# A change to a kernel

A Trainium2 kernel in raw Bass. Each change is traced through the code before it is run; then its result is given, and at the end why.

## The inputs

From the reference program:

~~~python
kernel_name = 'mk_conv_preact_d4_conv_nchw64_r2_ce2bee'
~~~

The reference program's inputs, by name, type and shape:

~~~text
x: float32 [4, 32, 96, 96]
L0_conv_w_qkv: float32 [96, 32]
L0_conv_rel_h: float32 [1, 14, 1, 4]
L0_conv_rel_w: float32 [1, 1, 14, 4]
L1_conv_offset_w: float32 [18, 32, 3, 3]
L1_conv_offset_b: float32 [18]
L1_conv_mask_w: float32 [9, 32, 3, 3]
L1_conv_mask_b: float32 [9]
L1_conv_dcn_w: float32 [32, 32, 3, 3]
L2_conv_w1: float32 [32, 32, 16, 16, 2]
L2_conv_w2: float32 [32, 32, 16, 16, 2]
L2_conv_lin1_w: float32 [1024, 128]
L2_conv_lin1_b: float32 [128]
L2_conv_lin2_w: float32 [128, 32]
L2_conv_lin2_b: float32 [32]
L3_conv_w_hidden: float32 [192, 32, 1, 1]
L3_conv_b_hidden: float32 [192]
L3_conv_w_dw: float32 [192, 1, 3, 3]
L3_conv_b_dw: float32 [192]
L3_conv_w_out: float32 [32, 64, 1, 1]
L3_conv_b_out: float32 [32]
~~~

## The kernel

This version passes the check below. Parts that the changes do not touch are left out, as marked.

~~~python
from contextlib import ExitStack, contextmanager
import numpy as np
import concourse.bass as bass
from concourse import mybir
F=mybir.dt.float32; ALU=mybir.AluOpType; ACT=mybir.ActivationFunctionType; AX=mybir.AxisListType
B, C, H, W = 4, 32, 96, 96
P = B * C
NPIX = H * W
ds = bass.ds
XPARTS = 6
@contextmanager
def when(eng, flag):
# ... lines 13 to 17 left out
def stage_norm(nc, name, x_sb, xpad, pad, far=None, x_dram=None, loads=(), zeroed=None, blocks=()):
    wide = xpad.shape[2]
    with ExitStack() as ctx:
# ... lines 21 to 42 left out
        def _(sp):
            with when(sp, far):
                if x_dram is not None:
                    for k in range(XPARTS):
                        part = slice(k * NPIX // XPARTS, (k + 1) * NPIX // XPARTS)
# ... lines 48 to 86 left out
BLK, HALO, HEADS = 8, 3, 4
# ... lines 88 to 104 left out
def stage_attention(nc, x_dram, x_sb, wqkvT, rel, halves, headmask, ident_d, q_dram, v_dram):
# ... lines 106 to 109 left out
    with ExitStack() as outer:
        sb = lambda n, s, dt=F: outer.enter_context(nc.sbuf_tensor("at_" + n, s, dt))
# ... lines 112 to 116 left out
        half = sb("half", [P, 2])
        hm = sb("hm", [P, HEADS])
        ident = sb("ident", [P, P])
# ... lines 120 to 122 left out
        with ExitStack() as ctx:
            sem = lambda n: ctx.enter_context(nc.semaphore("ap_" + n))
# ... lines 125 to 178 left out
            def _(pe):
# ... lines 180 to 198 left out
                pixels = xp[:, :, :].rearrange("p r c -> p (r c)")
# ... lines 200 to 206 left out
        with ExitStack() as ctx:
            sem = lambda n: ctx.enter_context(nc.semaphore("at_" + n))
            sbc = lambda n, s, dt=F: ctx.enter_context(nc.sbuf_tensor("at_" + n, s, dt))
# ... lines 210 to 229 left out
            def rows(eng, step):
# ... lines 231 to 295 left out
            def _(dve):
# ... lines 297 to 308 left out
                def residual(w, gy, x):
                    y0, x0 = corner(gy, x)
                    xv = x_sb[:, :].rearrange("p (h w) -> p h w", h=H)[:, ds(y0, BLK), ds(x0, BLK)]
# ... lines 312 to 335 left out
            def _(act):
# ... lines 337 to 341 left out
                def exps(w, p, s):
                    wait(act, max_ready, w, 2, p + 1)
                    wait(act, pt_ready, w, B, 2 * p + 2 - 2 * B)
                    for b in range(2):
                        for j in range(2):
                            nc.scalar.activation(probs[s][p][:, b, j, :], sc[p][:, b, NK * j:NK * j + NK], ACT.Exp,
                                                 bias=nmx[s][:, 2 * p + b, j:j + 1], accum_out=sums[s][:, 2 * p + b, j:j + 1]).then_inc(exp_done, 1)
# ... lines 349 to 411 left out
def host_consts():
    p = np.arange(P)
    return dict(
        halves=np.stack([(p % D < D // 2), (p % D >= D // 2)], 1).astype(np.float32),
        headmask=((p % C)[:, None] // D == np.arange(HEADS)[None]).astype(np.float32),
        ident=np.eye(P, dtype=np.float32))
I32 = mybir.dt.int32
U32 = mybir.dt.uint32
TAPS = 9
TR = 8
NSTRIP, TPS = H // TR, TR * W // P
UNITS = TPS * B
EDGE = 2
TY, TX = H + 2 * EDGE, 112
TROWS = TY - 1
ENTRY = 4 * C
GROWS = 9
RING = 4
def stage_deform_far(nc, x_sb, convw, biasr, coord, base_ix, dcn, ident_d, xn_d, table, x_save, far):
# ... lines 431 to 439 left out
    with ExitStack() as outer:
        sb = lambda n, s, dt=F: outer.enter_context(nc.sbuf_tensor("df_" + n, s, dt))
        ident = sb("ident", [P, P])
        wc = sb("wc", [3 * C, 3, 27])
        wd = sb("wd", [P, TAPS, C])
        base = sb("base", [P, UNITS, 2, TAPS])
        bias = sb("bias", [P, 27])
        ixb = sb("ixb", [P, UNITS, TAPS])
        with ExitStack() as ctx:
            xp = ctx.enter_context(nc.sbuf_tensor("df_xp", [P, TY, TX], F))
            stage_norm(nc, "gnf", x_sb, xp, EDGE, far)
            sem = lambda n: ctx.enter_context(nc.semaphore("dt_" + n))
            rows = [ctx.enter_context(nc.sbuf_tensor(f"dt_rows{i}", [P, GROWS + 1, TX], F)) for i in range(2)]
            stage = [ctx.enter_context(nc.sbuf_tensor(f"dt_stage{i}", [TX, GROWS, B, 2, C], F)) for i in range(2)]
            zeros = ctx.enter_context(nc.sbuf_tensor("dt_zeros", [1, 64], F))
# ... lines 455 to 548 left out
        with ExitStack() as ctx:
            sem = lambda n: ctx.enter_context(nc.semaphore("df_" + n))
            sbc = lambda n, s, dt=F: ctx.enter_context(nc.sbuf_tensor("df_" + n, s, dt))
            psum = lambda n, s: ctx.enter_context(nc.psum_tensor("df_" + n, s, F))
# ... lines 553 to 565 left out
            cps = [psum(f"cps{i}", [P, 512]) for i in range(2)]
            tps = psum("tps", [P, 3, 512])
            ops = [psum(f"ops{i}", [P, 512]) for i in range(2)]
# ... lines 569 to 572 left out
            weighted, turned, turned_sb, mixed, added = sem("weighted"), sem("turned"), sem("turned_sb"), sem("mixed"), sem("added")
# ... lines 574 to 598 left out
            def _(pe):
                with when(pe, far):
# ... lines 601 to 617 left out
                    def mix(s, u):
# ... lines 619 to 668 left out
            def _(dve):
                with when(dve, far):
                    STEPS = 13
                    def coords(s, i):
# ... lines 673 to 679 left out
                        for h in range(2):
                            u0 = 12 * h
                            conv = cps[h][:, 0:324].rearrange("p (u o) -> p u o", u=12)
                            nc.vector.tensor_tensor(pos[:, u0:u0 + 12, :, :].rearrange("p u a k -> p u (a k)"), conv[:, :, 0:18],
                                                    base[:, u0:u0 + 12, :, :].rearrange("p u a k -> p u (a k)"), ALU.add).then_inc(conv_read, 1)
                            nc.vector.tensor_tensor(logit[:, u0:u0 + 12, :], conv[:, :, 18:27],
                                                    bias[:, 18:27].unsqueeze(1).broadcast_to([P, 12, 9]), ALU.add).then_inc(conv_read, 1)
                        wait(dve, conv_read, s, 4, 4)
                        nc.vector.tensor_scalar(base[:, :, 0, :], base[:, :, 0, :], float(TR), None, ALU.add).then_inc(logit_ready, 1)
# ... lines 689 to 704 left out
                    def strip(s, i, first, last):
# ... lines 706 to 708 left out
                        for u in range(UNITS):
                            wait(dve, gathered[u % RING], s, 16 * TAPS * (UNITS // RING), 16 * TAPS * (u // RING + 1))
                            nc.vector.tensor_tensor(gat[u % RING][:, :, :, :], gat[u % RING][:, :, :, :],
                                                    wt[i][:, u, :, :].unsqueeze(3).broadcast_to([P, TAPS, 4, C]), ALU.mult).then_inc(weighted, 1)
# ... lines 713 to 715 left out
                    def residual(s, t):
                        wait(dve, mixed, s, UNITS, B * t + B)
                        xv = x_sb[:, ds(s * (TR * W) + P * t, P)]
                        nc.vector.tensor_tensor(xv, xv, ops[t % 2][:, 0:P], ALU.add).then_inc(added, 1)
                    coords(0, 0)
                    strips(dve, strip)
def host_l1(ow, ob, mw, mb, dw):
    wk = np.concatenate([ow[0::2], ow[1::2], mw], 0)
    convw = np.ascontiguousarray(wk.transpose(3, 1, 2, 0).reshape(3 * C, 3, 27))
    bias = np.tile(np.concatenate([ob[0::2], ob[1::2], mb]), (P, 1))
    dcn = np.tile(dw.reshape(C, C, 9).transpose(1, 2, 0), (4, 1, 1))
    p = np.arange(P)
    k = np.arange(9)
    u = np.arange(UNITS)
    px = P * (u // B)[None, :] + p[:, None]
    r, c = px // W, px % W
    coord = np.zeros((P, UNITS, 2, 9), np.float32)
    coord[:, :, 0, :] = r[:, :, None] - 1 + (k // 3)[None, None]
    coord[:, :, 1, :] = c[:, :, None] - 1 + (k % 3)[None, None]
    ixb = np.zeros((P, UNITS, 9), np.float32)
    ixb[:] = (1 + (u % B) * TROWS * TX + EDGE * TX + EDGE)[None, :, None]
    return dict(convw=convw, bias=np.ascontiguousarray(bias), coord=coord, ixb=ixb, dcn=np.ascontiguousarray(dcn))
F16 = mybir.dt.float16
# ... lines 739 to 764 stand in the diff
        var_ready = ctx.enter_context(nc.semaphore(name + "_var_ready"))
        root_ready = ctx.enter_context(nc.semaphore(name + "_root_ready"))
        step_done = ctx.enter_context(nc.semaphore(name + "_step_done"))
        const_in = ctx.enter_context(nc.semaphore(name + "_const_in"))
        block = ctx.enter_context(nc.Block())
        mean, var, std, rstd, t = (agg[:, k:k + 1] for k in range(5))
        @block.sync
        def _(sp):
            for to, source in loads:
                sp.dma_start(to, source).then_inc(const_in, 16)
            sp.wait_ge(const_in, 16 * len(loads))
        @block.vector
        def _(dve):
            for k in range(18):
                nc.vector.bn_stats(stats[:, k, :], x_sb[:, k * 512:(k + 1) * 512]).then_inc(step_done, 1)
# ... lines 780 to 782 left out
            nc.vector.tensor_scalar(var, var, 1e-5, None, ALU.add).then_inc(var_ready, 1)
# ... lines 784 to 790 left out
            nc.vector.tensor_scalar(t, t, -0.5, 1.5, ALU.mult, ALU.add).then_inc(step_done, 1)
# ... lines 792 to 797 left out
def stage_deform_near(nc, x_sb, convw, convb, sel, bars, dcn, shifts, caps, ident_d, image, pixels, map_d, corner_d, x_save, far):
    with ExitStack() as ctx:
        sb = lambda n, s, dt=F: ctx.enter_context(nc.sbuf_tensor("dn_" + n, s, dt))
        sem = lambda n: ctx.enter_context(nc.semaphore("dn_" + n))
        psum = lambda n, s: ctx.enter_context(nc.psum_tensor("dn_" + n, s, F))
        agg = sb("agg", [P, 8])
# ... lines 804 to 825 stand in the diff
        scaled = sb("scaled", [NROWS, DPX])
# ... lines 827 to 841 stand in the diff
        conv_done, maps_ready, map_out, rep_in = sem("conv_done"), sem("maps_ready"), sem("map_out"), sem("rep_in")
        hats_ready, corner_ready, high_ready, least_ready = sem("hats_ready"), sem("corner_ready"), sem("high_ready"), sem("least_ready")
        corners_out, stack_in = sem("corners_out"), sem("stack_in")
        turned, pixrow_ready = sem("turned"), sem("pixrow_ready")
        mix_done, mix_dve, mix_act = sem("mix_done"), sem("mix_dve"), sem("mix_act")
        sample_done, contracted, added = sem("sample_done"), sem("contracted"), sem("added")
# ... lines 848 to 851 left out
        def _(sp):
            def store_image(g):
# ... lines 854 to 856 left out
                o = (EDGE + DR * g) * ICOLS
                sp.dma_start(image[:, o:o + DR * ICOLS], chunk[g % CRING][:, :, :].rearrange("p r c -> p (r c)")).then_inc(image_out[g % 2], 16)
            def load_slab(j):
                for g in range(j, min(j + 2, DTILES)):
                    stored(sp, image_out, 16, g)
                if j >= 2:
                    sp.wait_ge(conv_done, j - 1)
                for ky in range(3):
                    o = (DR * j + ky + EDGE - 1) * ICOLS
                    sp.dma_start(slab[j % 2][C * ky:C * ky + C, :, :, :].rearrange("p b r c -> p b (r c)"),
                                 image.rearrange("(b c) n -> c b n", b=B)[:, :, o:o + DR * ICOLS]).then_inc(slab_in[j % 2], 16)
            def store_pixels(g):
                sp.wait_ge(pixrow_ready, g + 1)
# ... lines 870 to 879 stand in the diff
                    stored(sp, pixels_out, 80, g)
# ... lines 881 to 893 stand in the diff
                    sp.wait_ge(corner_ready, 3 * j - 1)
                sp.dma_start(offs[:, :, :].rearrange("p a n -> p (a n)"),
                             map_d[j % 2, :, :, :].rearrange("b (k a) n -> (b k) (a n)", a=3).unsqueeze(1).broadcast_to([B * TAPS, 3, 3 * DPX])).then_inc(rep_in, 16)
# ... lines 897 to 910 stand in the diff
                sp.dma_start(x_save[:, t * DPX:(t + 1) * DPX], x_sb[:, t * DPX:(t + 1) * DPX]).then_inc(saved, 16)
            sp.wait_ge(zeroed, 1 + 2 * CRING)
            store_image(0)
            store_image(1)
            sp.dma_start(image[:, 0:EDGE * ICOLS], border[:, 0:EDGE, :].rearrange("p r c -> p (r c)")).then_inc(image_out[0], 16)
            sp.dma_start(image[:, (H + EDGE) * ICOLS:IROWS * ICOLS], border[:, :, :].rearrange("p r c -> p (r c)")).then_inc(image_out[0], 16)
            load_slab(0)
            store_image(2)
# ... lines 919 to 925 stand in the diff
            store_pixels(1)
            store_image(3)
            store_maps(1)
            load_patch(0)
            load_slab(2)
# ... lines 931 to 933 left out
            store_pixels(2)
            store_image(4)
            store_pixels(3)
            store_maps(2)
            load_slab(3)
            load_maps(2)
            store_image(5)
            for t in range(DTILES):
# ... lines 942 to 967 stand in the diff
                if kx == 2:
                    mm.then_inc(conv_done, 1)
            def turn(g):
# ... lines 971 to 1015 stand in the diff
            for kx in range(3):
                conv(0, kx)
            turn(2)
            for kx in range(3):
                conv(1, kx)
# ... lines 1021 to 1040 stand in the diff
            nc.tensor.transpose(cps[0:1, 0:P], lowest[:, 1:2], ident[:, :]).then_inc(conv_done, 1)
        @block.scalar
        def _(act):
            def bias_maps(j):
                act.wait_ge(conv_done, j + 1)
# ... lines 1046 to 1058 stand in the diff
            def hats_y(j):
# ... lines 1060 to 1069 stand in the diff
                nc.scalar.activation(hat_x[:, :, :], hat_x[:, :, :], ACT.Relu, bias=shift[:, 6:7], scale=-1.0).then_inc(hats_ready, 1)
            def high(j):
                act.wait_ge(corner_ready, 3 * j + 2)
                if j >= 1:
                    act.wait_ge(corners_out, 16 * j)
                nc.scalar.copy(split[:, 0, :, :], corner[:, :, :]).then_inc(high_ready, 1)
            def relu(s, b):
                act.wait_ge(mix_done, B * s + b + 1)
                if s >= 2:
                    act.wait_ge(sample_done, s - 1)
                nc.scalar.activation(mix[s % 2][b][:, :], mps[b][:, 0:COLS], ACT.Relu).then_inc(mix_act, 1)
            def prepare(j, part):
                if part == 0:
                    distance_y(j)
                    masks(j)
                if part == 1:
                    hats_y(j)
                    distance_x(j, 0)
                if part == 2:
                    distance_x(j, 1)
                    distance_x(j, 2)
# ... lines 1091 to 1098 stand in the diff
            for part in range(4):
                prepare(1, part)
            high(1)
            for b in (2, 3):
                relu(0, b)
            for t in range(DTILES):
                for k in range(DSTEPS):
                    s = DSTEPS * t + k
# ... lines 1107 to 1118 stand in the diff
                pool.wait_ge(hats_ready, HATS * j + 5)
                if j >= 1:
                    pool.wait_ge(corner_ready, 3 * j - 1)
                nc.gpsimd.tensor_tensor(scaled[:, :], hat_y, mask, ALU.mult).then_inc(corner_ready, 1)
            def corners(j):
                pool.wait_ge(hats_ready, HATS * j + 15)
                pool.wait_ge(corner_ready, 3 * j + 1)
                nc.gpsimd.tensor_tensor(corner[:, :, :], hat_x[:, :, :], scaled[:, :].unsqueeze(1).broadcast_to([NROWS, 3, DPX]), ALU.mult).then_inc(corner_ready, 1)
# ... lines 1127 to 1129 left out
            nc.gpsimd.memset(border[:, :, :], 0.0).then_inc(zeroed, 1)
            for i in range(CRING):
                nc.gpsimd.memset(chunk[i][:, :, 0:EDGE], 0.0).then_inc(zeroed, 1)
                nc.gpsimd.memset(chunk[i][:, :, W + EDGE:], 0.0).then_inc(zeroed, 1)
            for j in range(DTILES):
# ... lines 1135 to 1138 left out
        def _(dve):
            def normalise(g):
                if g == 0:
                    dve.wait_ge(zeroed, 1 + 2 * CRING)
                if g >= CRING:
                    stored(dve, image_out, 16, g - CRING)
                    dve.wait_ge(turned, g - CRING + 1)
                nc.vector.tensor_scalar(chunk[g % CRING][:, :, EDGE:EDGE + W], x_sb[:, DPX * g:DPX * (g + 1)].rearrange("p (h w) -> p h w", h=DR),
                                        mean, rstd, ALU.subtract, ALU.mult).then_inc(chunk_ready, 1)
            def keep_rows(g):
# ... lines 1149 to 1175 stand in the diff
            keep_rows(1)
            normalise(3)
            normalise(4)
            keep_rows(2)
            normalise(5)
            keep_rows(3)
            largest(0)
            largest(1)
            largest(2)
            for b in range(2):
                relu(0, b)
            for t in range(DTILES):
                for k in range(DSTEPS):
                    s = DSTEPS * t + k
# ... lines 1190 to 1203 stand in the diff
            nc.vector.tensor_reduce(lowest[:, 0:1], least[:, :], AX.X, ALU.max).then_inc(least_ready, 1)
            dve.wait_ge(least_ready, DTILES + 1)
            nc.vector.tensor_scalar(lowest[:, 1:2], lowest[:, 0:1], cap[:, 0:1], None, ALU.min).then_inc(least_ready, 1)
            dve.wait_ge(conv_done, DTILES + 1)
            nc.vector.tensor_reduce(bottom[:, :], cps[0:1, 0:P], AX.X, ALU.max).then_inc(least_ready, 1)
            dve.wait_ge(least_ready, DTILES + 3)
            nc.vector.tensor_scalar(far, bottom[:, :], 1.0, None, ALU.is_ge)
def host_l1d(ow, ob, mw, mb, dw):
    w3 = np.stack([ow[0::2], ow[1::2], mw], 1).reshape(27, C, 3, 3)
    convw = np.zeros((3, C, 3, C), np.float32)
    convw[:, :, :, 0:27] = w3.transpose(2, 1, 3, 0)
    bias = np.zeros((B, C), np.float32)
    bias[:, 0:27] = np.stack([ob[0::2], ob[1::2], mb], 1).reshape(27)
    caps = np.zeros((B, C), np.float32)
# ... lines 1218 to 1249 stand in the diff
            shifts[:, :, rho, c] = -(((rho - c - ty) % 3) - 1)[None, :]
# ... lines 1251 to 1257 stand in the diff
FW = 2 * KY + 2 * M2
NG = 4
GX = KX // NG
MODES = GX * KY
ZM = NG * B * 2
LRows = 8
def stage_fourier(nc, x_sb, fw_d, fh_d, ch_d, ih_d, iw_d, w1, w2, lin1, b1, lin2, b2, ident_d):
    with ExitStack() as outer:
        sb = lambda n, s, dt=F: outer.enter_context(nc.sbuf_tensor("fo_" + n, s, dt))
        ident = sb("ident", [P, P])
# ... lines 1268 to 1284 left out
        with ExitStack() as ctx:
            sem = lambda n: ctx.enter_context(nc.semaphore("ff_" + n))
            sbc = lambda n, s, dt=F: ctx.enter_context(nc.sbuf_tensor("ff_" + n, s, dt))
            psum = lambda n, s: ctx.enter_context(nc.psum_tensor("ff_" + n, s, F))
            stats = sbc("stats", [P, 18, 6])
            agg = sbc("agg", [P, 8])
            rows = [sbc(f"rows{i}", [P, LRows, W]) for i in range(2)]
# ... lines 1292 to 1321 left out
            def _(dve):
                for k in range(18):
                    nc.vector.bn_stats(stats[:, k, :], x_sb[:, k * 512:(k + 1) * 512]).then_inc(step, 1)
# ... lines 1325 to 1327 left out
                nc.vector.tensor_scalar(var, var, 1e-5, None, ALU.add).then_inc(var_ready, 1)
# ... lines 1329 to 1343 left out
                def keep(g, s):
                    wait(dve, turned, g, 1, 1)
                    wait(dve, y_done, g, 1, -1)
                    nc.vector.tensor_copy(xt[s][:, :, :].rearrange("p r n -> p (r n)"), tps[s][0:W, :, :].rearrange("p k n -> p (k n)")).then_inc(xt_ready, 1)
# ... lines 1348 to 1364 left out
            def _(act):
                act.wait_ge(var_ready, 1)
                nc.scalar.activation(std, var, ACT.Sqrt).then_inc(root_ready, 1)
                def keep(g, s):
                    wait(act, y_done, g, 1, 1)
                    nc.scalar.copy(y[:, :, ds(g * LRows, LRows)], yps[s][:, 0:LRows * FW].rearrange("p (r f) -> p f r", r=LRows)).then_inc(y_sb, 1)
# ... lines 1371 to 1428 left out
        with ExitStack() as ctx:
            sem = lambda n: ctx.enter_context(nc.semaphore("fb_" + n))
            sbc = lambda n, s, dt=F: ctx.enter_context(nc.sbuf_tensor("fb_" + n, s, dt))
            psum = lambda n, s: ctx.enter_context(nc.psum_tensor("fb_" + n, s, F))
# ... lines 1433 to 1440 left out
            mps = [psum(f"mps{i}", [P, 512]) for i in range(2)]
            hps = psum("hps", [P, 512])
            cps = psum("cps", [P, 512])
            tps = [psum(f"tps{i}", [P, 512]) for i in range(2)]
            ops = [psum(f"ops{i}", [P, 512]) for i in range(2)]
# ... lines 1446 to 1448 left out
            gturned, gt_sb, back, added = sem("gturned"), sem("gt_sb"), sem("back"), sem("added")
# ... lines 1450 to 1486 left out
            def _(dve):
# ... lines 1488 to 1496 left out
                def keep(k, s):
                    wait(dve, mixed, k, 1, 1)
                    for q in range(NG):
                        nc.vector.tensor_copy(o[:, :, q, ds(k, 1), :].rearrange("p b k (y r) -> p (b k) y r", r=2),
                                              mps[s][0:C, :].rearrange("p (y q b r) -> p q b y r", y=KY, q=NG, r=2)[:, q]).then_inc(o_sb, 1)
# ... lines 1502 to 1517 left out
                for q in range(H // 4):
                    dve.wait_ge(back, q + 1)
                    xv = x_sb[:, 4 * W * q:4 * W * q + 4 * W]
                    nc.vector.scalar_tensor_tensor(xv, ops[q % 2][:, 0:4 * W], corr[:, 0:1], xv, ALU.add, ALU.add).then_inc(added, 1)
            @block.tensor
            def _(pe):
                def mix(k, s):
# ... lines 1525 to 1575 left out
def host_l2():
    f8 = np.float64
    def cft(n, f):
# ... lines 1579 to 1583 left out
        T = np.cos(k[:, None] * np.arccos(nodes)[None])
# ... lines 1585 to 1606 left out
    kx = np.concatenate([np.arange(16), np.arange(H - 16, H)])
# ... lines 1608 to 1631 left out
STRIP = TR * W
NPP = STRIP // P
HALF = STRIP // 2
def stage_fftconv(nc, x_sb, whid, wdw, bdw, wout, bout, ones_d, dft_d, out):
    with ExitStack() as outer:
        sb = lambda n, s, dt=F: outer.enter_context(nc.sbuf_tensor("fc_" + n, s, dt))
# ... lines 1638 to 1647 left out
        with ExitStack() as ctx:
            sem = lambda n: ctx.enter_context(nc.semaphore("fc_" + n))
            sbc = lambda n, s, dt=F: ctx.enter_context(nc.sbuf_tensor("fc_" + n, s, dt))
            psum = lambda n, s: ctx.enter_context(nc.psum_tensor("fc_" + n, s, F))
# ... lines 1652 to 1662 left out
            ops = psum("ops", [P, 512])
# ... lines 1664 to 1732 left out
            def _(dve):
# ... lines 1734 to 1751 left out
                def residual(s, h):
                    wait(dve, out_done, s, 2, h + 1)
                    xv = x_sb[:, ds(s * STRIP + HALF * h, HALF)]
# ... lines 1755 to 1781 left out
            def _(pe):
                def rows(i, b, at, n):
# ... lines 1784 to 1850 left out
def host_l3(wh, bh, wd, bdw, wo, bo):
    wh, wd = wh.reshape(192, C), wd.reshape(192, 3, 3)
# ... lines 1853 to 1862 left out
    r, c = np.arange(64) // 8, np.arange(64) % 8
    th = 2 * np.pi * (r[:, None] * r[None] + c[:, None] * c[None]) / 8
    z = np.zeros((5, P, P))
# ... lines 1866 to 1872 left out
    return dict(whid=whid, wdw=wdw, bdw=bd, wout=wout, bout=np.tile(bo, 4)[:, None], ones=ones.reshape(3, B, -1),
                dft=np.ascontiguousarray(z.transpose(1, 0, 2)).astype(np.float32))
def program(nc, a, out):
    dram = lambda n, s, dt=F: nc.dram_tensor(n, s, dt, kind="Internal").ap()
    with ExitStack() as ctx:
        x_sb = ctx.enter_context(nc.sbuf_tensor("x_sb", [P, NPIX], F))
        stage_attention(nc, a["x"], x_sb, a["wqkvT"], a["rel"], a["halves"], a["headmask"], a["ident"],
                        dram("attention_queries", [P, NROW, NROW, Q64]), dram("attention_values", [VROWS, P]))
        with ExitStack() as deform:
# ... lines 1882 to 1888 stand in the diff
        stage_fourier(nc, x_sb, a["fw"], a["fh"], a["ch"], a["ih"], a["iw"], a["w1"], a["w2"],
                      a["lin1"], a["b1"], a["lin2"], a["b2"], a["ident"])
        stage_fftconv(nc, x_sb, a["whid"], a["wdw"], a["bdw"], a["wout"], a["bout"], a["ones"], a["dft"], out)
def kernel(**inputs):
    import concourse.bacc as bacc
    from concourse.bass_utils import run_bass_kernel_spmd
    i = {k: np.asarray(v) for k, v in inputs.items()}
    qkv = i["L0_conv_w_qkv"].reshape(3, C, C).transpose(2, 0, 1)
    rel = np.concatenate([i["L0_conv_rel_h"].reshape(WIN, D // 2), i["L0_conv_rel_w"].reshape(WIN, D // 2)], 1).T
    deform = [i["L1_conv_" + n] for n in ("offset_w", "offset_b", "mask_w", "mask_b", "dcn_w")]
    arrays = dict(
        x=i["x"].reshape(P, NPIX), wqkvT=qkv, rel=np.tile(rel, (P // D, 1)), **host_consts(),
# ... lines 1901 to 1912 left out
~~~

## The check

Each version is built for the chip and then run in the instruction-level simulator with its race detector on. The run must end, and the outputs must be finite and agree with the reference within bounds. A version can fail by a data race, a semaphore race, a deadlock, NaN or inf, wrong values, a read of memory that it has not written, or a refusal by the build. The simulator fills memory that was never written with NaN and refuses most reads of bytes that still belong to an earlier tile.

## Change 1, to the kernel above

~~~diff
--- before.py
+++ after.py
@@ -739,26 +739,29 @@
 DR = 4
 DPX = DR * W
 DTILES = H // DR
-DBW = 12
-DSTEPS = W // DBW
-THIRD = W // 3
-PX = DR * DBW
-COLS = TAPS * PX
-PATCH = (DR + 4) * (DBW + 4)
+HBW = 4
+DBW = 2 * HBW
+NBLK = W // DBW
+PER = 3
+DSTEPS = NBLK // PER
+PX = DR * HBW
+COLS = PER * TAPS * PX
+REACH = HBW + 4
+PATCH = 2 * (DR + 4) * REACH
 IROWS, ICOLS = H + 2 * EDGE + 1, W + 2 * EDGE
-PROWS, PBLK = H + 2 * EDGE, DSTEPS + 1
+PROWS, PBLK = H + 2 * EDGE, NBLK + 1
 NROWS = TAPS * B * 3
-DATA = 18
-STACK = DATA + DR + 4 + DBW + 4
+DATA = 36
+STACK = DATA + DR + 4 + REACH
 UNIT = 32.0
 BARRIER = 4.0
 CRING = 3
 HATS = 15
 NSTEP = DTILES * DSTEPS
 def relu_count(s, b):
-    return b + 1 if s == 0 else 3 * s + b
-def kept_count(s):
-    return 3 * s + 5 if s + 1 < NSTEP else 3 * s + 3
+    return b + 1 if s == 0 else 4 * s - 1 + b
+def kept_count(s, h):
+    return 4 * s + 5 + h if s + 1 < NSTEP else 4 * s + 3 + h
 def stage_stats(nc, name, x_sb, agg, loads):
     with ExitStack() as ctx:
         stats = ctx.enter_context(nc.sbuf_tensor(name + "_stats", [P, 18, 6], F))
@@ -804,22 +807,22 @@
         wconv = sb("wconv", [3 * C, 3, C])
         bconv = sb("bconv", [P, 1])
         selw = sb("selw", [STACK, PATCH], F16)
-        wd = sb("wd", [P, 2 + B, C])
+        wd = sb("wd", [P, TAPS, P])
         shift = sb("shift", [NROWS, 7])
         cap = sb("cap", [P, 1])
         ident = sb("ident", [P, P])
-        stack = [sb(f"stack{i}", [STACK, B, TAPS, 3 * DR, THIRD], F16) for i in range(2)]
+        stack = [sb(f"stack{i}", [STACK, B, TAPS, NBLK, PX], F16) for i in range(2)]
         stage_stats(nc, "gn1", x_sb, agg,
                     loads=((wconv[:, :, :], convw), (bconv[:, :], convb), (selw[:, :], sel), (shift[:, :], shifts), (cap[:, :], caps),
                            (wd[:, :, :], dcn), (ident[:, :], ident_d),
-                           *((stack[i][DATA:STACK, :, :, :, :].rearrange("p b t m i -> p (b t m i)"), bars) for i in range(2))))
+                           *((stack[i][DATA:STACK, :, :, :, :].rearrange("p b t k n -> p (b t k n)"), bars) for i in range(2))))
         mean, rstd = agg[:, 0:1], agg[:, 3:4]
         chunk = [sb(f"chunk{i}", [P, DR, ICOLS]) for i in range(CRING)]
         border = sb("border", [P, 3, ICOLS])
         slab = [sb(f"slab{i}", [3 * C, B, DR, ICOLS]) for i in range(2)]
-        maps = [sb(f"maps{i}", [P, 3 * DR, THIRD]) for i in range(2)]
+        maps = [sb(f"maps{i}", [P, 2, NBLK * PX]) for i in range(2)]
         pixrow = [sb(f"pixrow{i}", [ICOLS, DR, P]) for i in range(2)]
-        patch = [sb(f"patch{i}", [PATCH, DSTEPS, P]) for i in range(2)]
+        patch = [sb(f"patch{i}", [PATCH, NBLK, P]) for i in range(2)]
         offs = sb("offs", [NROWS, 3, DPX])
         hat_y, off_x, mask = (offs[:, a, :] for a in range(3))
         hat_x = sb("hat_x", [NROWS, 3, DPX])
@@ -827,15 +830,14 @@
         corner = sb("corner", [NROWS, 3, DPX])
         split = sb("split", [NROWS, 2, 3, DPX], F16)
         mix = [[sb(f"mix{i}_{b}", [PATCH, COLS]) for b in range(B)] for i in range(2)]
-        sampled = [sb(f"sampled{i}", [P, TAPS, 3 * DR, THIRD]) for i in range(2)]
+        sampled = [sb(f"sampled{i}", [P, TAPS, 2, NBLK * PX]) for i in range(2)]
         least = sb("least", [P, DTILES])
         lowest = sb("lowest", [P, 2])
         bottom = sb("bottom", [1, 1])
         mps = [psum(f"mps{b}", [P, 512]) for b in range(B)]
-        sps = psum("sps", [P, 512])
+        sps = [psum(f"sps{h}", [P, 512]) for h in range(2)]
         ops = psum("ops", [P, 512])
         cps = psum("cps", [P, 512])
-        rps = psum("rps", [P, 512])
         zeroed, chunk_ready, saved = sem("zeroed"), sem("chunk_ready"), sem("saved")
         image_out, slab_in = [sem(f"image_out{i}") for i in range(2)], [sem(f"slab_in{i}") for i in range(2)]
         pixels_out, patch_in = [sem(f"pixels_out{i}") for i in range(2)], [sem(f"patch_in{i}") for i in range(2)]
@@ -870,10 +872,10 @@
                 if g >= 2:
                     stored(sp, pixels_out, 80, g - 2)
                 for r in range(DR):
-                    sp.dma_start(pixels[DR * g + EDGE + r, :, 0:DSTEPS, :].rearrange("q k n -> k q n"),
+                    sp.dma_start(pixels[DR * g + EDGE + r, :, 0:NBLK, :].rearrange("q k n -> k q n"),
                                  pixrow[g % 2][0:W, r, :]).then_inc(pixels_out[g % 2], 16)
                 o = DR * g + EDGE
-                sp.dma_start(pixels[o:o + DR, 0:2 * EDGE, DSTEPS, :].rearrange("r q n -> q r n"),
+                sp.dma_start(pixels[o:o + DR, 0:2 * EDGE, NBLK, :].rearrange("r q n -> q r n"),
                              pixrow[g % 2][W:ICOLS, :, :]).then_inc(pixels_out[g % 2], 16)
             def load_patch(j):
                 for g in range(j, min(j + 2, DTILES)):
@@ -881,13 +883,16 @@
                 if j >= 2:
                     sp.wait_ge(sample_done, DSTEPS * (j - 1))
                 rows = pixels[DR * j:DR * j + DR + 4, :, :, :]
-                sp.dma_start(patch[j % 2][0:(DR + 4) * DBW, :, :], rows[:, :, 0:DSTEPS, :].rearrange("r q k n -> (r q) k n")).then_inc(patch_in[j % 2], 16)
-                sp.dma_start(patch[j % 2][(DR + 4) * DBW:PATCH, :, :].rearrange("p k n -> p (k n)"),
-                             rows[:, 0:4, 1:PBLK, :].rearrange("r q k n -> r q (k n)")).then_inc(patch_in[j % 2], 16)
+                side = (DR + 4) * REACH
+                sp.dma_start(patch[j % 2][0:side, :, :].rearrange("p k n -> p (k n)"),
+                             rows[:, :, 0:NBLK, :].rearrange("r q k n -> (r q) (k n)")).then_inc(patch_in[j % 2], 16)
+                for i in range(2):
+                    sp.dma_start(patch[j % 2][side + i * side // 2:side + (i + 1) * side // 2, :, :].rearrange("p k n -> p (k n)"),
+                                 rows[:, HBW * (1 - i):HBW * (2 - i), i:NBLK + i, :].rearrange("r q k n -> r q (k n)")).then_inc(patch_in[j % 2], 16)
             def store_maps(j):
-                sp.wait_ge(maps_ready, j + 1)
+                sp.wait_ge(maps_ready, 2 * j + 2)
                 for b in range(B):
-                    sp.dma_start(map_d[j % 2, b, :, :], maps[j % 2][C * b:C * b + 27, :, :].rearrange("p m i -> p (m i)")).then_inc(map_out, 16)
+                    sp.dma_start(map_d[j % 2, b, :, :], maps[j % 2][C * b:C * b + 27, :, :].rearrange("p h n -> p (h n)")).then_inc(map_out, 16)
             def load_maps(j):
                 sp.wait_ge(map_out, 16 * B * (j + 1))
                 if j >= 1:
@@ -897,14 +902,15 @@
             def store_corners(j):
                 sp.wait_ge(corner_ready, 3 * j + 3)
                 if j >= 2:
-                    sp.wait_ge(stack_in, 16 * (j - 1))
+                    sp.wait_ge(stack_in, 32 * (j - 1))
                 sp.dma_start(corner_d[j % 2, :, :], split[:, :, :, :].rearrange("p h s n -> p (h s n)")).then_inc(corners_out, 16)
             def load_stack(j):
                 sp.wait_ge(corners_out, 16 * (j + 1))
                 if j >= 2:
                     sp.wait_ge(mix_done, B * DSTEPS * (j - 1))
-                sp.dma_start(stack[j % 2][0:DATA, :, :, :, :].rearrange("p b t m i -> p (b t) (m i)"),
-                             corner_d[j % 2, :, :].rearrange("(g r) (h n) -> (r h) g n", r=3, n=DPX)).then_inc(stack_in, 16)
+                for h in range(2):
+                    sp.dma_start(stack[j % 2][DATA // 2 * h:DATA // 2 * (h + 1), :, :, :, :].rearrange("p b t k n -> p (b t) (k n)"),
+                                 corner_d[j % 2, :, :].rearrange("(g r) (e n) -> (r e) g n", r=3, n=DPX)[:, :, DPX // 2 * h:DPX // 2 * (h + 1)]).then_inc(stack_in, 16)
             def save(t):
                 if t >= 1:
                     sp.wait_ge(saved, 16 * t)
@@ -919,7 +925,7 @@
             load_slab(1)
             for y in (0, H + EDGE):
                 sp.dma_start(pixels[y:y + EDGE, :, :, :].rearrange("r q k n -> (r q k n)").rearrange("(p n) -> p n", p=P),
-                             border[:, :, :].rearrange("p r c -> p (r c)")[:, 0:EDGE * DBW * PBLK]).then_inc(pixels_out[0], 16)
+                             border[:, :, :].rearrange("p r c -> p (r c)")[:, 0:EDGE * REACH * PBLK]).then_inc(pixels_out[0], 16)
             store_maps(0)
             load_maps(0)
             store_pixels(0)
@@ -942,26 +948,27 @@
                 if t + 1 < DTILES:
                     store_corners(t + 1)
                     load_patch(t + 1)
-                if t + 3 < DTILES:
-                    store_maps(t + 3)
-                if t + 4 < DTILES:
-                    load_slab(t + 4)
                 if t + 1 < DTILES:
                     load_stack(t + 1)
                 if t + 4 < DTILES:
-                    store_pixels(t + 4)
+                    load_slab(t + 4)
+                save(t)
+                if t + 3 < DTILES:
+                    store_maps(t + 3)
                 if t + 6 < DTILES:
                     store_image(t + 6)
-                save(t)
                 if t + 3 < DTILES:
                     load_maps(t + 3)
+                if t + 4 < DTILES:
+                    store_pixels(t + 4)
         @block.tensor
         def _(pe):
             def conv(j, kx):
                 if kx == 0:
                     pe.wait_ge(slab_in[j % 2], 48 * (j // 2 + 1))
                     if j >= 1:
-                        pe.wait_ge(maps_ready, j)
+                        pe.wait_ge(maps_ready, 2 * j)
+                    pe.wait_ge(pixrow_ready, j + 2 if j < 3 else min(j + 1, DTILES))
                 for b in range(B):
                     mm = nc.tensor.matmul(cps[C * b:C * b + C, 0:DPX], wconv[:, kx, :], slab[j % 2][:, b, :, kx + 1:kx + 1 + W],
                                           start=(kx == 0), stop=(kx == 2))
@@ -971,45 +978,44 @@
                 pe.wait_ge(chunk_ready, g + 1)
                 if g >= 1:
                     pe.wait_ge(pixrow_ready, g)
+                if g >= 2:
+                    pe.wait_ge(maps_ready, 2 * g if g >= 4 else 2 * g - 2)
                 for r in range(DR):
-                    mm = nc.tensor.transpose(rps[0:ICOLS, P * r:P * r + P], chunk[g % CRING][:, r, :], ident[:, :])
+                    mm = nc.tensor.transpose(cps[0:ICOLS, P * r:P * r + P], chunk[g % CRING][:, r, :], ident[:, :])
                 mm.then_inc(turned, 1)
             def spread(s):
                 t, k = divmod(s, DSTEPS)
                 if k == 0:
-                    pe.wait_ge(stack_in, 16 * (t + 1))
+                    pe.wait_ge(stack_in, 32 * (t + 1))
                 for b in range(B):
                     if s >= 1:
                         if b < 2:
                             pe.wait_ge(mix_dve, relu_count(s - 1, b))
                         else:
                             pe.wait_ge(mix_act, 2 * (s - 1) + b - 1)
-                    nc.tensor.matmul(mps[b][:, 0:COLS], selw[:, :], stack[t % 2][:, b, :, :, 4 * k:4 * k + 4], start=True, stop=True).then_inc(mix_done, 1)
+                    nc.tensor.matmul(mps[b][:, 0:COLS], selw[:, :], stack[t % 2][:, b, :, PER * k:PER * k + PER, :].rearrange("p t k n -> p k t n"), start=True, stop=True).then_inc(mix_done, 1)
             def sample(s):
                 t, k = divmod(s, DSTEPS)
                 if k == 0:
-                    pe.wait_ge(patch_in[t % 2], 32 * (t // 2 + 1))
+                    pe.wait_ge(patch_in[t % 2], 48 * (t // 2 + 1))
                 pe.wait_ge(mix_dve, relu_count(s, 1))
                 pe.wait_ge(mix_act, 2 * s + 2)
                 if s >= 1:
-                    pe.wait_ge(mix_dve, kept_count(s - 1))
-                for b in range(B):
-                    fours = mix[s % 2][b][:, 0:8 * PX].rearrange("p (u g n) -> p u g n", u=2, g=4)
-                    for g in range(4):
-                        nc.tensor.matmul(sps[C * g:C * g + C, 2 * PX * b:2 * PX * b + 2 * PX], patch[t % 2][:, k, C * b:C * b + C], fours[:, :, g, :], start=True, stop=True)
-                for b in range(B):
-                    mm = nc.tensor.matmul(sps[C * b:C * b + C, 8 * PX:COLS], patch[t % 2][:, k, C * b:C * b + C], mix[s % 2][b][:, 8 * PX:COLS], start=True, stop=True)
+                    pe.wait_ge(mix_dve, kept_count(s - 1, 1))
+                side, n = PATCH // 2, TAPS * PX
+                for i in range(PER):
+                    for b in range(B):
+                        for h in range(2):
+                            mm = nc.tensor.matmul(sps[h][C * b:C * b + C, n * i:n * i + n], patch[t % 2][side * h:side * h + side, PER * k + i, C * b:C * b + C],
+                                                  mix[s % 2][b][side * h:side * h + side, n * i:n * i + n], start=True, stop=True)
                 mm.then_inc(sample_done, 1)
             def contract(t, k):
                 if k == 0:
-                    pe.wait_ge(mix_dve, kept_count(DSTEPS * t + DSTEPS - 1))
+                    pe.wait_ge(mix_dve, kept_count(DSTEPS * t + DSTEPS - 1, 1))
                     if t >= 1:
-                        pe.wait_ge(added, t)
-                for b in range(B):
-                    w, n = (k, 2 * b + k) if k < 2 else (2 + b, 8)
-                    mm = nc.tensor.matmul(ops[C * b:C * b + C, 0:DPX], wd[:, w, :], sampled[t % 2][:, n, :, :].rearrange("p m i -> p (m i)"),
-                                          start=(k == 0), stop=(k == 2))
-                if k == 2:
+                        pe.wait_ge(added, 2 * t)
+                mm = nc.tensor.matmul(ops[:, 0:DPX], wd[:, k, :], sampled[t % 2][:, k, :, :].rearrange("p h n -> p (h n)"), start=(k == 0), stop=(k == TAPS - 1))
+                if k == TAPS - 1:
                     mm.then_inc(contracted, 1)
             turn(0)
             turn(1)
@@ -1021,20 +1027,20 @@
             turn(3)
             for kx in range(3):
                 conv(2, kx)
-            for kx in range(3):
-                conv(3, kx)
             spread(0)
             for t in range(DTILES + 1):
                 for k in range(DSTEPS):
                     s = DSTEPS * t + k
                     if s + 1 < NSTEP:
                         spread(s + 1)
-                    if k == 0 and t + 4 < DTILES:
+                    if t + 3 < DTILES:
+                        for kx in ((0, 1), (2,), (), ())[k]:
+                            conv(t + 3, kx)
+                    if k == 2 and t + 4 < DTILES:
                         turn(t + 4)
-                    if t >= 1 and 1 <= k < 4:
-                        contract(t - 1, k - 1)
-                    if t + 4 < DTILES and k >= 5:
-                        conv(t + 4, k - 5)
+                    if t >= 1:
+                        for tap in ((), (0, 1), (2, 3, 4), (5, 6, 7, 8))[k]:
+                            contract(t - 1, tap)
                     if t < DTILES:
                         sample(s)
             pe.wait_ge(least_ready, DTILES + 2)
@@ -1046,13 +1052,15 @@
                 if j >= 2:
                     act.wait_ge(map_out, 16 * B * (j - 1))
                     act.wait_ge(least_ready, j - 1)
-                nc.scalar.activation(maps[j % 2][:, :, :].rearrange("p (r q) i -> p r q i", r=DR),
-                                     cps[:, 0:DPX].rearrange("p (r i q) -> p r q i", r=DR, q=3), ACT.Identity, bias=bconv[:, 0:1]).then_inc(maps_ready, 1)
+                for h in range(2):
+                    nc.scalar.activation(maps[j % 2][:, h, :].rearrange("p (k r c) -> p k r c", k=NBLK, r=DR),
+                                         cps[:, 0:DPX].rearrange("p (r k h c) -> p h k r c", r=DR, k=NBLK, h=2)[:, h, :, :, :],
+                                         ACT.Identity, bias=bconv[:, 0:1]).then_inc(maps_ready, 1)
             def distance_y(j):
                 act.wait_ge(rep_in, 16 * (j + 1))
-                rows = hat_y.rearrange("p (r n) -> p r n", r=DR)
+                rows = hat_y.rearrange("p (m r c) -> p m r c", r=DR, c=HBW)
                 for c in range(3):
-                    part = rows[:, c:DR:3, :]
+                    part = rows[:, :, c:DR:3, :]
                     nc.scalar.activation(part, part, ACT.Abs, bias=shift[:, c:c + 1], scale=UNIT).then_inc(hats_ready, 1)
             def masks(j):
                 nc.scalar.activation(mask, mask, ACT.Sigmoid).then_inc(hats_ready, 1)
@@ -1060,10 +1068,10 @@
                 act.wait_ge(hats_ready, HATS * j + 3)
                 nc.scalar.activation(hat_y, hat_y, ACT.Relu, bias=shift[:, 6:7], scale=-1.0).then_inc(hats_ready, 1)
             def distance_x(j, q):
-                source = off_x.rearrange("p (r q i) -> p r q i", r=DR, q=3)[:, :, q, :]
+                source = off_x.rearrange("p (m c) -> p m c", c=HBW)[:, :, q:HBW:3]
                 for e in range(3):
                     c = 3 + (e - q) % 3
-                    nc.scalar.activation(hat_x[:, e, :].rearrange("p (r q i) -> p r q i", r=DR, q=3)[:, :, q, :], source,
+                    nc.scalar.activation(hat_x[:, e, :].rearrange("p (m c) -> p m c", c=HBW)[:, :, q:HBW:3], source,
                                          ACT.Abs, bias=shift[:, c:c + 1], scale=UNIT).then_inc(hats_ready, 1)
             def hats_x(j):
                 act.wait_ge(hats_ready, HATS * j + 14)
@@ -1091,8 +1099,9 @@
                 if part == 3:
                     hats_x(j)
             bias_maps(0)
+            prepare(0, 0)
             bias_maps(1)
-            for part in range(4):
+            for part in range(1, 4):
                 prepare(0, part)
             high(0)
             bias_maps(2)
@@ -1107,12 +1116,13 @@
                     if s + 1 < NSTEP:
                         for b in (2, 3):
                             relu(s + 1, b)
-                    if t + 3 < DTILES and k == 0:
+                    if k == 1 and t + 3 < DTILES:
                         bias_maps(t + 3)
-                    if t + 2 < DTILES and 1 <= k < 5:
-                        prepare(t + 2, k - 1)
-                    if t + 2 < DTILES and k == 6:
-                        high(t + 2)
+                    if t + 2 < DTILES:
+                        for part in ((0, 1), (2,), (3,), ())[k]:
+                            prepare(t + 2, part)
+                        if k == 3:
+                            high(t + 2)
         @block.gpsimd
         def _(pool):
             def scale(j):
@@ -1149,27 +1159,29 @@
                 dve.wait_ge(turned, g + 1)
                 if g >= 2:
                     stored(dve, pixels_out, 80, g - 2)
-                nc.vector.tensor_copy(pixrow[g % 2][:, :, :].rearrange("p r n -> p (r n)"), rps[0:ICOLS, :]).then_inc(pixrow_ready, 1)
+                nc.vector.tensor_copy(pixrow[g % 2][:, :, :].rearrange("p r n -> p (r n)"), cps[0:ICOLS, :]).then_inc(pixrow_ready, 1)
             def largest(j):
-                dve.wait_ge(maps_ready, j + 1)
-                nc.vector.tensor_reduce(least[:, j:j + 1], maps[j % 2][:, :, :].rearrange("p m i -> p (m i)"), AX.X, ALU.max, apply_absolute_value=True).then_inc(least_ready, 1)
+                dve.wait_ge(maps_ready, 2 * j + 2)
+                nc.vector.tensor_reduce(least[:, j:j + 1], maps[j % 2][:, :, :].rearrange("p h n -> p (h n)"), AX.X, ALU.max, apply_absolute_value=True).then_inc(least_ready, 1)
             def relu(s, b):
                 dve.wait_ge(mix_done, B * s + b + 1)
                 if s >= 2:
                     dve.wait_ge(sample_done, s - 1)
                 nc.vector.tensor_scalar(mix[s % 2][b][:, :], mps[b][:, 0:COLS], 0.0, None, ALU.max).then_inc(mix_dve, 1)
-            def keep(s):
+            def keep(s, h):
                 t, k = divmod(s, DSTEPS)
                 dve.wait_ge(sample_done, s + 1)
                 if k == 0 and t >= 2:
                     dve.wait_ge(contracted, t - 1)
-                nc.vector.tensor_copy(sampled[t % 2][:, :, :, 4 * k:4 * k + 4],
-                                      sps[:, 0:COLS].rearrange("p (t m j) -> p t m j", t=TAPS, j=4)).then_inc(mix_dve, 1)
+                nc.vector.tensor_copy(sampled[t % 2][:, :, h, PER * PX * k:PER * PX * (k + 1)].rearrange("p t (k n) -> p t k n", k=PER),
+                                      sps[h][:, 0:COLS].rearrange("p (k t n) -> p t k n", k=PER, t=TAPS)).then_inc(mix_dve, 1)
             def residual(t):
                 dve.wait_ge(contracted, t + 1)
                 dve.wait_ge(saved, 16 * (t + 1))
-                xv = x_sb[:, t * DPX:t * DPX + DPX].rearrange("p (r i q) -> p r q i", r=DR, q=3)
-                nc.vector.tensor_tensor(xv, xv, ops[:, 0:DPX].rearrange("p (r q i) -> p r q i", r=DR, q=3), ALU.add).then_inc(added, 1)
+                for h in range(2):
+                    xv = x_sb[:, t * DPX:t * DPX + DPX].rearrange("p (r k h c) -> p h k r c", r=DR, k=NBLK, h=2)[:, h, :, :, :]
+                    half = ops[:, DPX // 2 * h:DPX // 2 * (h + 1)].rearrange("p (k r c) -> p k r c", k=NBLK, r=DR)
+                    nc.vector.tensor_tensor(xv, xv, half, ALU.add).then_inc(added, 1)
             for g in range(3):
                 normalise(g)
             keep_rows(0)
@@ -1190,14 +1202,15 @@
                     if s + 1 < NSTEP:
                         for b in range(2):
                             relu(s + 1, b)
-                    if k == 0 and t + 4 < DTILES:
-                        keep_rows(t + 4)
                     if k == 1 and t + 6 < DTILES:
                         normalise(t + 6)
-                    if k == 2 and t + 3 < DTILES:
+                    if k == 2 and t + 4 < DTILES:
+                        keep_rows(t + 4)
+                    if k == 3 and t + 3 < DTILES:
                         largest(t + 3)
-                    keep(s)
-                    if k == 4 and t >= 1:
+                    for h in range(2):
+                        keep(s, h)
+                    if k == 3 and t >= 1:
                         residual(t - 1)
             residual(DTILES - 1)
             dve.wait_ge(least_ready, DTILES)
@@ -1218,32 +1231,31 @@
     caps[:, 0:27:3] = 2
     caps[:, 1:27:3] = 2
     taps = dw.reshape(C, C, TAPS)
-    wd = np.zeros((4, C, 2 + B, C), np.float32)
-    for g in range(4):
-        for u in range(2):
-            wd[g, :, u, :] = taps[:, :, 4 * u + g].T
-        wd[g, :, 2 + g, :] = taps[:, :, 8].T
+    wd = np.zeros((B, C, TAPS, B, C), np.float32)
+    for b in range(B):
+        wd[b, :, :, b, :] = taps.transpose(1, 2, 0)
     p = np.arange(PATCH)
-    main = (DR + 4) * DBW
-    r = np.where(p < main, p // DBW, (p - main) // 4)
-    q = np.where(p < main, p % DBW, DBW + (p - main) % 4)
+    side = PATCH // 2
+    u = (p - side) % (side // 2)
+    r = np.where(p < side, p // REACH, u // HBW)
+    q = np.where(p < side, p % REACH, HBW * ((p - side) // (side // 2)) + u % HBW)
     sel = np.zeros((STACK, PATCH), np.float16)
-    for rho in range(3):
-        for half in range(2):
-            for sigma in range(3):
-                sel[6 * rho + 3 * half + sigma, (r % 3 == rho) & (q % 3 == sigma)] = UNIT ** -2
+    for h in range(2):
+        for rho in range(3):
+            for half in range(2):
+                for sigma in range(3):
+                    sel[DATA // 2 * h + 6 * rho + 3 * half + sigma, (p // side == h) & (r % 3 == rho) & (q % 3 == sigma)] = UNIT ** -2
     sel[DATA + r, p] = 1
     sel[DATA + DR + 4 + q, p] = 1
     ty, tx = np.arange(TAPS) // 3, np.arange(TAPS) % 3
-    bars = np.zeros((STACK - DATA, B, TAPS, DR, 3, THIRD), np.float16)
-    py = np.arange(DR)
-    px = 3 * (np.arange(THIRD) % 4)[None, :] + np.arange(3)[:, None]
+    bars = np.zeros((STACK - DATA, B, TAPS, NBLK, DR, HBW), np.float16)
+    at = np.arange(HBW)
     for e in range(DR + 4):
-        off = e - py[None, :] - ty[:, None]
-        bars[e] = np.where((off < 0) | (off > 2), -BARRIER, 0)[None, :, :, None, None]
-    for e in range(DBW + 4):
-        off = e - px[None] - tx[:, None, None]
-        bars[DR + 4 + e] = np.where((off < 0) | (off > 2), -BARRIER, 0)[None, :, None, :, :]
+        off = e - at[None, :] - ty[:, None]
+        bars[e] = np.where((off < 0) | (off > 2), -BARRIER, 0)[None, :, None, :, None]
+    for e in range(REACH):
+        off = e - at[None, :] - tx[:, None]
+        bars[DR + 4 + e] = np.where((off < 0) | (off > 2), -BARRIER, 0)[None, :, None, None, :]
     shifts = np.zeros((B, TAPS, 3, 7), np.float32)
     for rho in range(3):
         for c in range(3):
@@ -1251,7 +1263,7 @@
             shifts[:, :, rho, 3 + c] = -(((c - tx) % 3) - 1)[None, :]
     shifts[:, :, :, 6] = 1
     return dict(convw=convw.reshape(3 * C, 3, C), convb=bias.reshape(P, 1), caps=caps.reshape(P, 1), sel=sel, bars=bars.reshape(STACK - DATA, -1),
-                dcnbd=wd.reshape(P, 2 + B, C), shifts=UNIT * shifts.reshape(NROWS, 7))
+                dcnbd=wd.reshape(P, TAPS, P), shifts=UNIT * shifts.reshape(NROWS, 7))
 KX, KY = 32, 16
 M1 = M2 = 4
 L1_IN, HIDN = C * M1 * M2 * 2, 128
@@ -1882,7 +1894,7 @@
             x_save = dram("deform_save", [P, NPIX])
             far = deform.enter_context(nc.sbuf_tensor("far", [1, 1], I32))[:, :]
             stage_deform_near(nc, x_sb, a["near_convw"], a["near_convb"], a["near_sel"], a["near_bars"], a["near_dcnbd"], a["near_shifts"], a["near_caps"],
-                              a["ident"], dram("near_image", [P, IROWS * ICOLS]), dram("near_pixels", [PROWS, DBW, PBLK, P]), dram("near_maps", [2, B, 3 * TAPS, DPX]),
+                              a["ident"], dram("near_image", [P, IROWS * ICOLS]), dram("near_pixels", [PROWS, REACH, PBLK, P]), dram("near_maps", [2, B, 3 * TAPS, DPX]),
                               dram("near_corners", [2, NROWS, 6 * DPX], F16), x_save, far)
             stage_deform_far(nc, x_sb, a["convw"], a["bias"], a["coord"], a["ixb"], a["dcn"], a["ident"],
                              dram("deform_image", [P, TY, TY]), dram("deform_table", [1 + B * TROWS * TX, ENTRY]), x_save, far)
~~~

### Trace

1. Hunks in order.
 - Constants: HBW=4, DBW=8, NBLK=12, PER=3, DSTEPS=4, PX=16, COLS=432, REACH=8, PATCH=128, PBLK=13, DATA=36, STACK=52, NSTEP=96, new relu_count/kept_count.
 - Buffers: wd, stack, maps, patch, sampled reshaped; sps becomes two banks, rps goes.
 - SP: pixels, patch, maps, corners and stack transfers, with a reordered tile loop.
 - PE: conv, turn (now into cps), spread, sample, contract and the loop.
 - ACT: bias_maps twice per tile, hat views, loop. DVE: keep_rows from cps, keep(s,h), residual in halves, loop.
 - Host: wd, sel, bars. Program: pixels DRAM shape.

2. Space. stack per slot: 4·9·12·16·2 = 13,824 B, before 4·9·12·32·2 = 27,648; falls by 27,648 over two. patch: 12·128·4 = 6,144 against 9·128·4 = 4,608 (DSTEPS was 8, so 4,096); up 4,096 over two. wd: 9·128·4 = 4,608 against 768. maps stay 384 fp32. sampled stays 9·384. mix: COLS 432 both times. The total shrinks. PSUM: mps 4, sps 2, ops, cps = 8 banks; fits.

3. DVE counts in mix_dve. Order: relu(0,0), relu(0,1) = 1, 2; at s: relu(s+1,0), relu(s+1,1), keep(s,0), keep(s,1). After s=0: relus 3, 4, keeps 5, 6. relu_count(1,b) = 3+b: matches. kept_count(0,h) = 5+h: matches. s=95: previous total 2+4·95 = 382; keeps 383, 384; the formula gives 4·95+3+h = 383+h. Matches.

4. mix_act: relu(s,2), relu(s,3) give 2s+1, 2s+2; spread waits 2(s-1)+b-1, for b=2: 2s-1, b=3: 2s. Matches.

5. cps is shared by conv, turn, bias_maps and keep_rows. PE prelude: turn(0), turn(1), conv 0, turn(2), conv 1, then a left-out line or two (turn(3) printed), conv 2; conv 3 moved into the loop. Is each write ordered after the bank's reader?
 - turn(1): pixrow_ready≥1. conv(0): pixrow_ready≥2, after turn(1) is read. turn(2): pixrow_ready≥2, maps_ready≥2, so bias_maps(0) has read. conv(1): pixrow_ready≥3, maps_ready≥2. turn(3): pixrow≥3, maps≥4, after conv(1). conv(2): pixrow≥4, maps≥4. All close.
 - Loop t: conv(t+3) at k=0,1, turn(t+4) at k=2. conv(3): maps≥6, pixrow ≥ min(4,24) = 4, covering turn(3). turn(4): pixrow≥4, maps≥8, which is bias_maps(3). conv(4): pixrow≥5, maps≥8. Last: conv(23) at t=20: pixrow≥24, and turn(23) came at t=19. The final transpose into cps waits least_ready≥DTILES+2, after largest(23), itself after maps_ready≥48. Closes.

6. Deadlock in the prelude? keep_rows(3) on DVE needs turned 4, and turn(3) needs maps≥4, so bias_maps(1). ACT: bias_maps(0), prepare(0,0), bias_maps(1). prepare(0,0) waits rep_in≥16, so load_maps(0) on SP must pass before anything that needs bias_maps(1). SP order: load_slab(0), store_image(2), load_slab(1) (images 1, 2), borders, store_maps(0) (maps_ready≥2, from bias_maps(0)), load_maps(0). conv(0) needs pixrow_ready≥2, so keep_rows(1) on DVE.
 DVE: normalise 0–2, keep_rows(0), keep_rows(1), normalise(3) (images 0 stored, turned≥1), normalise(4), keep_rows(2): waits turned≥3, turn(2), after conv(0) and maps≥2, and pixels_out of 0. store_pixels(0) sits after load_maps(0): fine. normalise(5): chunk of image 2, turned≥3. keep_rows(3): pixels of 1, stored before store_image(3).
 SP next: store_pixels(1) pixrow≥2, store_image(3), store_maps(1): maps≥4, from bias_maps(1), needing conv(1), which needs slab 1, pixrow≥3. load_patch(0), load_slab(2): images 2, 3 and conv_done≥1. store_pixels(2), store_image(4), store_pixels(3): pixrow≥4, turn(3) needing maps≥4. store_maps(2): maps≥6, conv(2) needing slab 2. load_slab(3): images 3, 4, conv_done≥2. Each is met earlier.
 bias_maps(2) waits map_out 64 and least_ready≥1: largest(0) follows keep_rows(3) on DVE, which needs turn(3), before conv(2). Good. largest(2) needs bias_maps(2), which needs least_ready≥1. Good. ACT before bias_maps(2): prepare(0,·), high(0), corner_ready from Pool: off hats. Good.

7. Loop liveness. At t=0, k=0 PE: spread(1), conv(3,0..1), sample(0). conv(3) needs slab_in[1]≥96, loaded in the prelude. k=1: conv(3,2). ACT bias_maps(3) at k=1 after relu(2,·), which needs spread(2), issued at PE k=1 before conv(3,2): fine. It waits map_out 128, least_ready≥2. k=2: spread(3), turn(4): maps≥8. DVE keep_rows(4) at k=2 after relu(3,·), normalise(6) at k=1. turn(4) chunk_ready≥5 done. keep_rows(4) waits pixels 2 stored, prelude. sample(2) follows turn(4). normalise(6): chunk 0, image 3, turned≥4. Fine.
 k=3: spread(4) waits stack_in≥64. SP at t=0: store_corners(1), load_patch(1) (pixels 1, 2), load_stack(1), load_slab(4) (images 4, 5; conv_done≥3), save, store_maps(3): maps≥8, store_image(6): normalise(6), load_maps(3), store_pixels(4). corners(1) come from prelude prepare(1). Fine.
 Does load_slab(4) need image 5? Stored in prelude. At t: load_slab(t+4) uses image t+5, stored at iteration t-1. Good. conv_done≥t+3 is conv(t+2), in PE iteration t-1. Good. load_patch(t+1) waits sample_done≥4t and pixels t+1, t+2: stored by iteration t-2. load_stack(t+1) waits mix_done≥16t, done in iteration t-1.
 load_maps(t+3) waits (partly left out, corner_ready 3j-1 = 3t+8) for scale(t+2), whose hats are prepared by ACT at iteration t, k=0–2, from rep_in of t+2 loaded at t-1. ACT bias_maps(t+3) at k=1 waits map_out 16·4·(t+2), i.e. maps t+1 stored. prepare(t+2,0) at k=0 waits rep_in for t+2: load_maps(t+2) in iteration t-1 follows scale(t+1), iteration t-1. SP's save(t-1), before it, awaits only x_sb saves. No cycle. high(t+2) at k=3 waits corners_out≥16(t+2), i.e. store_corners(t+1), SP's first act in t, gated by stack_in for t-1. Good.

8. Contract and residual. k=1..3 do taps 0–8; start at tap 0, stop at 8, one group on ops. k=0 waits kept_count(4t+3,1), added≥2t; residual adds two per tile. contract(t-1) at PE k=1 before sample(4t+1): DVE issues keep(4t-1) earlier; residual(t-1) sits at DVE k=3 after keep(s), needing sample(4t+3) on PE, after contract's last tap. At PE t+1, k=1, contract(t) waits added≥2t, from residual(t-1) at DVE t, k=3. At t=24 the loop runs k=0..3 with no sample, residual(23) outside: contracted≥24 met. keep(s) at k=0 with t≥2 waits contracted≥t-1: contract(t-2) at PE t-1. But sampled[t%2] h=1 write is in order too. Good.

9. sample: lhsT partitions 64h..64h+63, rhs same 64, output partitions 32b, bank sps[h], columns 144i. Row tile 64h, so K=64 at base 64. The PSUM page warns two TensorE writes from different row tiles into one bank collide; h=0 goes to bank sps[0], h=1 to sps[1], so each row tile has its own bank. start=True on each clears bits only; nothing accumulates. Bank 432 ≤ 512. But mps is written by K=52 matmul in other banks, and conv K=96 in cps. Closes.
 Could a 52-row spread or a prior different-shape matmul share a bank with another row tile? No; sps only has these.

10. Operand shapes. spread rhs: stack[:, b, :, 3k:3k+3, :] to p k t n: 4 dims, 3·9·16 = 432, output 2-D. Partition plus three free dims; k steps 16, t 192. Legal for a moving operand with three free dims. bias_maps: view p k r c (three free) and cps p h k r c indexed; k step 8, r 96, c 1: three free, fine. keep: output p t k n, t step 384, k and n contiguous; input t step 16, k 144. Fine. keep across h fine. residual: x_sb k, r, c three free dims; half contiguous 192.
 distance_y: hat_y p m r c, m = 24, r c:DR:3, c=4; c=0 gives rows 0, 3. Fine. distance_x: m=96, q:4:3; q=0 gives 0, 3. Each counts: hats y 3, mask 1, y relu 1, x 9, x relu 1 = 15 = HATS. hats_y waits 15j+3, hats_x 15j+14. Pool's waits 5 and 15 agree.

11. Three free dims with PE column groups: contract is full K=128, M=128, rhs 384 contiguous. wd[b,c_in,tap,b,c_out] = taps[o,i,tap] transposed (1,2,0): right. Output order h k r c matches residual's half.

12. DMA. pixels [100,8,13,128]. store_pixels: pixels[y,:,0:12,:] "q k n -> k q n", x = 8k+q from pixrow[0:96]: source [96,128], destination [12,8,128]: count agrees. Tail: 4 columns to q=0..3, block 12. load_patch side=64: main (r q)(k n), q step 13·128, r step 8·13·128 mergeable: yes. i=0: partitions 64–95, q 4..7, blocks 0..11; i=1: 96–127, q 0..3, blocks 1..12. So half 1 covers x 8k+4..8k+11: right. Block 12's q 0..3 is written; main reads blocks 0..11. Rows' border: EDGE·REACH·PBLK = 208 from border 300. Total 2·8·13·128 = 128·208. patch_in 48 each. pixels_out: 4+1 = 80; the borders add to slot 0, as earlier.
 load_stack: source (r e) g n, e covers 6 half·sigma: 18 rows, columns 192h..; destination [18, 36, 192]. stack_in 32; both loads on one counter. store_corners waits stack_in≥32(j-1): could increments of load j-1 count towards load j-2? load_stack(j-1) is issued on SP before store_corners(j), and waits corners_out(j-1) only; store_corners(j) needs 32(j-1), loads 0..j-2. For j=2, needs 32 with load 0 and load 1 both in flight: load 1's parts could meet it. 

13. Correction of step 12: store_corners(2) sits at t=1, after store_maps(3), whose maps_ready≥8 comes from bias_maps(3), placed after ACT's relu(2,·), hence after spread(0)'s wait. That wait is ordered. Then what orders load_stack(1) against `pe.wait_ge(stack_in, 32 * (t + 1))` at spread(0)? For j≥2, load_patch(j) waits sample_done≥4(j-1); PE puts tile j-1's first spread, with its stack_in wait, before that last sample, so loads are kept apart. For j=1 load_patch has no such wait, nor does load_stack(1) wait on mix_done. Formerly store_maps(3) stood between and gave the order through relu(1,·) and spread(0). Now it stands after. load_stack(1) waits only corners_out≥32, from store_corners(1), from corner_ready≥6; high(1) precedes ACT's relu(0,·), and prepare(1) needs only maps. Nothing there needs spread(0). Lines 931 to 933, presumably the first corner and stack transfers, are unseen; the printed helpers hold no stack_in wait for j below 2.
 So four 16-increments can be in flight on stack_in while PE waits for 32. One half of load 0 plus one of load 1, or partial counts, meet it. The DMA page warns of exactly this: two transfers in flight on one semaphore.

14. Host: sel rows 18h+6rho+3half+sigma match the stack's (r e) order; bars match NBLK, DR, HBW. Values are sound. Weighing: counts, banks, shapes and liveness close; the moved load_stack leaves stack_in's first wait open to load 1's increments. The forecast is a semaphore race at spread(0).

Verdict before the run: it fails with a semaphore race (chance of passing: 14 in 100).

### Result

The version failed with a semaphore race.

~~~text
SemaphoreRace: SP (I-4794) increments semaphore 158:dn_stack_in from 32 to 48 and is not ordered after PE (I-5681)'s wait for it >= 32, which can be met by SP (I-4750) (incremented it to 16), SP (I-4751) (incremented it to 32) and also by SP (I-4751) (incremented it to 32) and this update: on hardware the wait may pass after either.
~~~

## Trying a fix

Step 13 found it: SP's I-4750 and I-4751 are load_stack(0)'s halves, I-4794 is load_stack(1)'s first half, and PE's I-5681 is spread(0)'s wait for dn_stack_in at 32. The repair must place tile j's halves after tile j-1's first spread.

~~~diff
--- before.py
+++ after.py
@@ -907,6 +907,6 @@
             def load_stack(j):
                 sp.wait_ge(corners_out, 16 * (j + 1))
-                if j >= 2:
-                    sp.wait_ge(mix_done, B * DSTEPS * (j - 1))
+                if j >= 1:
+                    sp.wait_ge(mix_done, B * DSTEPS * (j - 1) + 1)
                 for h in range(2):
                     sp.dma_start(stack[j % 2][DATA // 2 * h:DATA // 2 * (h + 1), :, :, :, :].rearrange("p b t k n -> p (b t) (k n)"),
~~~

For load_stack(1) the wait is mix_done at 1, from spread(0)'s first matmul, which follows PE's stack_in wait. The same order then covers store_corners(2). Later tiles wait for one matmul more, which load_patch(j) already implies through sample_done. spread(0) needs only transfers from before SP's tile loop, so no deadlock should arise. The remaining risk is a second fault in the reshaped views or values, hidden by this early stop. Chance of passing: 84 in 100.

The patched version passed the check.

The run shows the race gone and no further fault. It was not run on a chip. The patch cures the fault: `load_stack(1)`, and all that follows it on SP, gives up starting before `spread(0)`'s first matmul. For j ≥ 2 `load_patch(j)` already gave the order. "The repair must" is false: waiting until the earlier load has landed would also do. The call `load_stack(0)` is not printed, so naming it rests on the message.

## Why change 1 failed

The rule is in the message, and the Trainium skill's DMA page states it too: two DMAs in flight on one semaphore can let a wait pass early. Before the change, `store_maps(t + 3)` stood ahead of `load_stack(t + 1)` and held it back through `bias_maps(3)` and `relu(1, b)`. That page records stale reads on trn2.

The trace in hindsight. Step 13 decided it, and its account of j ≥ 2 through `sample_done` holds.

Its ground for "That wait is ordered" is not enough: the order it gives for `store_corners(2)` runs through `spread(0)`, whose own wait load 1 can meet, so it does not prove that load 0 landed. The conclusion likely holds by another path: `store_corners(2)` first waits `corner_ready` ≥ 9, whose last increment (left out) presumably waits for `high(2)`, and ACT issues `high(2)` after `relu(4, b)`, hence after `spread(4)`'s wait for 64. In the patched version load 1 starts after `spread(0)`'s wait, which settles `store_corners(2)` too.

Step 7 is false in "waits (partly left out, corner_ready 3j-1 = 3t+8) for scale(t+2)": 3(t+2)+2 is the increment of `corners(t+2)`; `scale(t+2)` gives 3t+7. "Partly left out" is false as well: by the line numbers `load_maps` is printed whole. No cycle follows. Step 12 says that `load_stack(j-1)` "waits corners_out(j-1) only"; that holds for `load_stack(1)`, but from `load_stack(2)` on it also waits for `mix_done`, as step 7 has it. Step 5's "a left-out line or two" is false without effect: by the line numbers `turn(3)` directly follows `conv(1, kx)`.

Step 13 presumed load 0 in the left-out lines; the message, with two earlier increments on SP, supports it.

To carry over. When a DMA load that shares a completion semaphore with an earlier load is moved up its queue, check which wait it used to follow. If no other wait holds it until the earlier load has landed or its consumer has passed its wait, its increments can meet that consumer's count.
